# A change to a kernel

A Trainium2 kernel in Tile for eight cores. Each change is traced through the code before it is run; then its result is given, and at the end why.

## The inputs

From the reference program:

~~~python
kernel_name = 'mk_xattn_ffn_d1_seqx_r4_ef2cb3'
~~~

The reference program's inputs, by name, type and shape, before any split over the cores:

~~~text
x: bfloat16 [16, 256, 512]
fside_S2_0: bfloat16 [256]
ctx_2048: bfloat16 [16, 256, 512]
L0_xattn_k: bfloat16 [32, 512]
L0_ffn_gate_w: bfloat16 [64, 512]
L0_ffn_gate_up_proj: bfloat16 [64, 512, 384]
L0_ffn_down_proj: bfloat16 [64, 192, 512]
L0_ffn_shared_gate_w: bfloat16 [384, 512]
L0_ffn_shared_up_w: bfloat16 [384, 512]
L0_ffn_shared_down_w: bfloat16 [512, 384]
~~~

## The kernel

This version passes the check below.

~~~python
import concourse.bass as bass
from concourse import mybir
from concourse.masks import make_identity
F16 = mybir.dt.float16
BF = mybir.dt.bfloat16
F32 = mybir.dt.float32
I32 = mybir.dt.int32
U32 = mybir.dt.uint32
ALU = mybir.AluOpType
ACT = mybir.ActivationFunctionType
AX = mybir.AxisListType
MESH = ("core_a", "core_b", "hbm")
NB, NH, NI, L, P = 16, 4, 8, 512, 128
EPS = 1e-5
def input_shard_spec():
    return {
        "x": (None, MESH, None),
        "ctx_2048": (None, MESH, None),
        "fside_S2_0": (MESH,),
        "L0_xattn_k": (MESH, None),
        "L0_ffn_gate_up_proj": (MESH, None, None),
        "L0_ffn_down_proj": (MESH, None, None),
    }
def kernel(tc, ins, outs):
    nc = tc.nc
    out = outs[0]
    G8 = [list(range(8))]
    x_d, c_d, k_d, sk_d = ins["x"], ins["ctx_2048"], ins["L0_xattn_k"], ins["fside_S2_0"]
    gw_d = ins["L0_ffn_gate_w"]
    gu_d, dn_d = ins["L0_ffn_gate_up_proj"], ins["L0_ffn_down_proj"]
    sg_d, su_d, sd_d = ins["L0_ffn_shared_gate_w"], ins["L0_ffn_shared_up_w"], ins["L0_ffn_shared_down_w"]
    kp = nc.dram_tensor("kpad", [NH, 640], BF)
    agd = nc.dram_tensor("agd", [8, NH, P, L], F16)
    rsi = nc.dram_tensor("rsi", [4096 + 128, L], BF)
    from contextlib import ExitStack
    def rev(ap):
        return ap[:, ::-1]
    with ExitStack() as es:
        cst = es.enter_context(tc.sbuf_pool(name="cst", bufs=1))
        wk = es.enter_context(tc.sbuf_pool(name="wk", bufs=2))
        yp = es.enter_context(tc.sbuf_pool(name="yp", bufs=3))
        ps = es.enter_context(tc.psum_pool(name="ps", bufs=1))
        def pst(shape, dt, tag, bufs):
            return ps.tile(shape, dt, name=tag, tag=tag, bufs=bufs)
        zk = cst.tile([NH, 128], BF, name="zk")
        nc.gpsimd.memset(zk[:], 0.0)
        nc.gpsimd.dma_start(out=kp[:, 0:128], in_=zk[:])
        nc.scalar.dma_start(out=kp[:, 128:640], in_=k_d[:, :])
        x_sb = cst.tile([P, NH, L], BF, name="x_sb")
        c_sb = cst.tile([P, NH, L], BF, name="c_sb")
        T = cst.tile([P, NH, L], BF, name="T")
        kap = kp[:, :]
        skb = cst.tile([P, 32], BF, name="skb")
        gw = cst.tile([64, L], BF, name="gw")
        sgw = cst.tile([P, 3, L], BF, name="sgw")
        suw = cst.tile([P, 3, L], BF, name="suw")
        sdw = cst.tile([P, 4, 384], BF, name="sdw")
        wgu = cst.tile([P, 8, 4, 384], BF, name="wgu", tag="big")
        wdn = cst.tile([96, 8, 2, L], BF, name="wdn")
        for h in range(NH):
            nc.sync.dma_start(out=x_sb[:, h, :], in_=x_d[:, h * NI:(h + 1) * NI, :].rearrange("b i l -> i b l"))
            nc.sync.dma_start(out=c_sb[:, h, :], in_=c_d[:, h * NI:(h + 1) * NI, :].rearrange("b i l -> i b l"))
            if h == 0:
                nc.scalar.dma_start(out=T[:], in_=bass.AP(kap.tensor, 1, [[1, P], [640, NH], [1, L]]))
                nc.sync.dma_start(out=skb[:], in_=sk_d[:].unsqueeze(0).to_broadcast([P, 32]))
        nc.sync.dma_start(out=gw[:], in_=gw_d[:, :])
        nc.sync.dma_start(out=sgw[:], in_=sg_d[:, :].rearrange("(a p) f -> p a f", p=P))
        nc.sync.dma_start(out=suw[:], in_=su_d[:, :].rearrange("(a p) f -> p a f", p=P))
        nc.sync.dma_start(out=sdw[:], in_=sd_d[:, :].rearrange("(a p) f -> p a f", p=P))
        for e in range(8):
            nc.sync.dma_start(out=wgu[:, e], in_=gu_d[e].rearrange("(a p) f -> p a f", p=P))
            nc.sync.dma_start(out=wdn[:, e], in_=dn_d[e].rearrange("(a p) f -> p a f", p=96))
        zt = cst.tile([P, 4, L], BF, name="zt")
        nc.vector.memset(zt[:], 0.0)
        for q in range(8):
            nc.sync.dma_start(out=rsi[q * 512:(q + 1) * 512, :].rearrange("(p a) f -> p a f", a=4), in_=zt[:])
        idh = cst.tile([P, P], F16, name="idh")
        idb = cst.tile([P, P], BF, name="idb")
        make_identity(nc, idh[:])
        make_identity(nc, idb[:])
        E = cst.tile([P, NB], F16, name="E")
        with nc.allow_low_precision(reason="0/1 entries"):
            nc.vector.tensor_reduce(out=E[:], in_=idh[:].rearrange("p (i b) -> p b i", b=NB), axis=AX.X, op=ALU.add)
        Sel = cst.tile([P, 8 * 144], F16, name="Sel")
        nc.gpsimd.memset(Sel[:], 0.0)
        nc.vector.tensor_copy(Sel[:].rearrange("p (j x) -> p j x", x=144)[:, :, 0:NB], E[:].unsqueeze(1).to_broadcast([P, NI, NB]))
        Mi = cst.tile([P, NI], F32, name="Mi")
        nc.vector.tensor_reduce(out=Mi[:], in_=idh[:].rearrange("p (i b) -> p i b", b=NB), axis=AX.X, op=ALU.add)
        skm = cst.tile([P, NH, NI], F32, name="skm")
        nc.vector.tensor_tensor(out=skm[:], in0=skb[:].rearrange("p (h i) -> p h i", i=NI), in1=Mi[:].unsqueeze(1).to_broadcast([P, NH, NI]), op=ALU.mult)
        skp = cst.tile([P, NH], F32, name="skp")
        nc.vector.tensor_reduce(out=skp[:], in_=skm[:], axis=AX.X, op=ALU.add)
        Bo = cst.tile([P, NH, P], F16, name="Bo")
        for h in range(NH):
            nc.gpsimd.tensor_scalar(out=Bo[:, h, :].rearrange("p (j b) -> p j b", b=NB), in0=E[:].unsqueeze(1).to_broadcast([P, NI, NB]), scalar1=skp[:, h:h + 1], scalar2=None, op0=ALU.mult)
        U = cst.tile([P, P], BF, name="U")
        nc.gpsimd.memset(U[:], 1.0)
        nc.gpsimd.affine_select(out=U[:], in_=U[:], pattern=[[1, P]], compare_op=ALU.is_gt, fill=0.0, base=0, channel_multiplier=-1)
        io_s = cst.tile([P, P], F16, name="io_s")
        nc.gpsimd.iota(io_s[:], pattern=[[1, P]], base=0, channel_multiplier=0, allow_small_or_imprecise_dtypes=True)
        io_t = cst.tile([P, 32], F32, name="io_t")
        nc.gpsimd.iota(io_t[:], pattern=[[1, 32]], base=0, channel_multiplier=0, allow_small_or_imprecise_dtypes=True)
        io_p = cst.tile([P, 1], F32, name="io_p")
        nc.gpsimd.iota(io_p[:], pattern=[[1, 1]], base=0, channel_multiplier=1, allow_small_or_imprecise_dtypes=True)
        dump_p = cst.tile([P, 1], F32, name="dump_p")
        nc.gpsimd.iota(dump_p[:], pattern=[[1, 1]], base=4096, channel_multiplier=1, allow_small_or_imprecise_dtypes=True)
        pi = cst.tile([P, 1], I32, name="pi")
        nc.gpsimd.iota(pi[:], pattern=[[1, 1]], base=0, channel_multiplier=1)
        pr = cst.tile([P, 2], I32, name="pr")
        nc.vector.tensor_scalar(out=pr[:, 0:1], in0=pi[:], scalar1=7, scalar2=9, op0=ALU.bitwise_and, op1=ALU.logical_shift_left)
        nc.vector.tensor_scalar(out=pr[:, 1:2], in0=pi[:], scalar1=3, scalar2=None, op0=ALU.logical_shift_right)
        prf = cst.tile([P, 2], F32, name="prf")
        nc.vector.tensor_copy(prf[:], pr[:])
        rst = cst.tile([P, 8, 32], F16, name="rst")
        nc.vector.memset(rst[:], 1.0)
        nc.vector.memset(rst[:, :, 0:1], 0.0)
        RH = cst.tile([P, 8, 36], F16, name="RH")
        for e in range(8):
            nc.vector.tensor_copy(RH[:, e, 33:35], prf[:])
        nc.vector.memset(RH[:, :, 35:36], 1.0)
        mhalf = cst.tile([P, 1], F32, name="mhalf")
        nc.gpsimd.memset(mhalf[:], -0.5)
        gwT = cst.tile([P, 4, 64], BF, name="gwT")
        tp = pst([P, 4, 64], BF, "tp", 1)
        for f in range(4):
            nc.tensor.transpose(tp[:, f, :], gw[:, f * P:(f + 1) * P], idb[0:64, 0:64])
        nc.vector.tensor_copy(gwT[:], tp[:])
        WT_g = cst.tile([P, 4, 384], BF, name="WT_g")
        WT_u = cst.tile([P, 4, 384], BF, name="WT_u")
        WT_d = cst.tile([P, 3, L], BF, name="WT_d")
        def weight_T(k):
            src, dst, n, a = ((sgw, WT_g, 4, k), (suw, WT_u, 4, k - 3), (sdw, WT_d, 3, k - 6))[0 if k < 3 else 1 if k < 6 else 2]
            t = pst([P, n, P], BF, "tp", 1)
            for f in range(n):
                nc.tensor.transpose(t[:, f, :], src[:, a, f * P:(f + 1) * P], idb[:])
            nc.scalar.copy(dst[:, :, a * P:(a + 1) * P], t[:])
        xnT = cst.tile([P, 4, NH, P], F16, name="xnT")
        x2b = cst.tile([P, NH, L], BF, name="x2b")
        S = cst.tile([64, NB, NH, NI], BF, name="S")
        RT = cst.tile([P, 8, 32], BF, name="RT")
        rs_x = cst.tile([P, NH], F32, name="rs_x")
        mv_x = cst.tile([P, NH, 2], F32, name="mv_x")
        hid = cst.tile([P, 3, NH * P], F16, name="hid")
        vs, crs, ws, vcT, css, accs, xns, lgs, mxs, nms, exs, sms, rss, mvs, wts = ({} for _ in range(15))
        kvs, ys, yes, ycs = {}, {}, {}, {}
        def stats_x(h):
            st = wk.tile([P, 6], F32, name="stx")
            nc.vector.bn_stats(out=st[:], in_=x_sb[:, h, :])
            nc.vector.bn_aggr(out=mv_x[:, h, :], in_=st[:])
            nc.vector.tensor_scalar(out=rs_x[:, h:h + 1], in0=mv_x[:, h, 1:2], scalar1=EPS, scalar2=None, op0=ALU.add)
            nc.gpsimd.tensor_tensor(out=rs_x[:, h:h + 1], in0=rs_x[:, h:h + 1], in1=mhalf[:], op=ALU.pow)
        def prep(h):
            crs[h] = wk.tile([P, L], F16, name="cr")
            nc.gpsimd.tensor_copy(crs[h][:], c_sb[:, h, ::-1])
            vs[h] = wk.tile([P, L], F16, name="v")
            nc.vector.tensor_scalar(out=vs[h][:], in0=x_sb[:, h, ::-1], scalar1=mv_x[:, h, 0:1], scalar2=rs_x[:, h:h + 1], op0=ALU.subtract, op1=ALU.mult)
        def prep_w(h):
            ws[h] = wk.tile([P, L], F16, name="w_")
            nc.gpsimd.tensor_tensor(out=ws[h][:], in0=vs[h][:], in1=crs[h][:], op=ALU.mult)
        def prep_T(h):
            t = pst([P, 8, P], F16, "tp", 1)
            for m in range(4):
                nc.tensor.transpose(t[:, m, :], vs[h][:, (3 - m) * P:(4 - m) * P], idh[:])
            for m in range(4):
                nc.tensor.transpose(t[:, 4 + m, :], crs[h][:, (3 - m) * P:(4 - m) * P], idh[:])
            vcT[h] = wk.tile([P, 8, P], F16, name="vcT")
            nc.scalar.copy(vcT[h][:], t[:])
        def kv(s):
            h, g = divmod(s, 4)
            kvs[s] = yp.tile([P, 4, 2, P], F16, name="KV", bufs=4)
            for jj in range(2):
                j = g * 2 + jj
                va = vcT[h][:, 0:4, :].rearrange("p m (i b) -> p m i b", b=NB)
                ca = vcT[h][:, 4:8, j * 16:(j + 1) * 16].unsqueeze(2).to_broadcast([P, 4, NI, NB])
                nc.vector.tensor_tensor(out=kvs[s][:, :, jj, :].rearrange("p m (i b) -> p m i b", b=NB), in0=va, in1=ca, op=ALU.mult)
        def Y(s):
            h, g = divmod(s, 4)
            y = ys[s] = pst([P, 2, L], F32, "y", 2)
            for jj in range(2):
                for m in range(4):
                    nc.tensor.matmul(y[:, jj, m * P:], lhsT=kvs[s][:, m, jj, :], rhs=T[:, h, 0:L - m * P], start=(m == 0), stop=(m == 3), skip_group_check=True)
        def YE(s):
            yes[s] = yp.tile([P, 2, L], F16, name="ye")
            nc.scalar.copy(yes[s][:], ys[s][:])
        def YC(s):
            h, g = divmod(s, 4)
            ycs[s] = yp.tile([P, 2, L], F16, name="yc")
            nc.vector.tensor_tensor(out=ycs[s][:], in0=yes[s][:], in1=c_sb[:, h, :].unsqueeze(1).to_broadcast([P, 2, L]), op=ALU.mult)
        def SL(s):
            h, g = divmod(s, 4)
            if g == 0:
                accs[h] = pst([P, L], F32, "acc", 2)
                nc.tensor.matmul(accs[h][:], lhsT=idb[:], rhs=x_sb[:, h, :], start=True, stop=False)
            if g == 3:
                nc.tensor.matmul(accs[h][:], lhsT=idh[:], rhs=css[h][:], start=False, stop=False)
            for jj in range(2):
                j = g * 2 + jj
                nc.tensor.matmul(accs[h][:], lhsT=Sel[:, j * P:(j + 1) * P], rhs=ycs[s][:, jj, :], start=False, stop=(j == 7))
        def SP(h):
            sp_ = pst([P, L], F32, "sm", 1)
            nc.tensor.matmul(sp_[:], lhsT=Bo[:, h, :], rhs=ws[h][:], start=True, stop=True)
            lgs["sp"] = sp_
        def CS(h):
            css[h] = wk.tile([P, L], F16, name="cs")
            nc.vector.tensor_tensor(out=css[h][:], in0=lgs["sp"][:, ::-1], in1=c_sb[:, h, :], op=ALU.mult)
        def ln_a(h):
            st = wk.tile([P, 6], F32, name="bst")
            mvs[h] = wk.tile([P, 2], F32, name="bmv")
            rss[h] = wk.tile([P, 1], F32, name="brs")
            nc.vector.bn_stats(out=st[:], in_=accs[h][:])
            nc.vector.bn_aggr(out=mvs[h][:], in_=st[:])
            nc.vector.tensor_scalar(out=rss[h][:], in0=mvs[h][:, 1:2], scalar1=EPS, scalar2=None, op0=ALU.add)
            nc.gpsimd.tensor_tensor(out=rss[h][:], in0=rss[h][:], in1=mhalf[:], op=ALU.pow)
        n_ag = [0]
        def ln_b(h, cc):
            nb = wk.tile([P, 1], F32, name="nb")
            nc.vector.scalar_tensor_tensor(out=nb[:], in0=mvs[h][:, 0:1], scalar=-1.0, in1=rss[h][:], op0=ALU.mult, op1=ALU.mult)
            xns[h] = wk.tile([P, L], F16, name="xn")
            nc.scalar.activation(out=xns[h][:], in_=accs[h][:], func=ACT.Identity, bias=nb[:], scale=rss[h][:])
            n_ag[0] += cc.remote_dma_broadcast_einops(agd[:, h, :, :], xns[h][:], remote_sem=sem_ag, repeat="R p l -> S R p l")
            nc.scalar.copy(x2b[:, h, :], accs[h][:])
        def g_T(h):
            t3 = pst([P, 4, P], F16, "tp", 1)
            for m in range(4):
                nc.tensor.transpose(t3[:, m, :], xns[h][:, m * P:(m + 1) * P], idh[:])
            nc.scalar.copy(xnT[:, :, h, :], t3[:])
        def g_lg(h):
            lg = lgs[h] = pst([P, 64], F32, "sm", 1)
            for f in range(4):
                nc.tensor.matmul(lg[:], lhsT=xnT[:, f, h, :], rhs=gwT[:, f, :], start=(f == 0), stop=(f == 3))
            mxs[h] = wk.tile([P, 8], F32, name="mx")
            nc.vector.max(out=mxs[h][:], in_=lg[:])
            nms[h] = wk.tile([P, 1], F32, name="nm")
            nc.vector.tensor_scalar(out=nms[h][:], in0=mxs[h][:, 0:1], scalar1=-1.0, scalar2=None, op0=ALU.mult)
        def g_ex(h):
            exs[h] = wk.tile([P, 64], F32, name="ex")
            sms[h] = wk.tile([P, 1], F32, name="smx")
            nc.scalar.activation(out=exs[h][:], in_=lgs[h][:], func=ACT.Exp, bias=nms[h][:], scale=1.0, accum_out=sms[h][:])
        def g_wt(h):
            rc = wk.tile([P, 1], F32, name="rc")
            nc.vector.reciprocal(rc[:], sms[h][:])
            nc.vector.tensor_scalar(out=exs[h][:], in0=exs[h][:], scalar1=rc[:], scalar2=1e-30, op0=ALU.mult, op1=ALU.max)
            wts[h] = wk.tile([P, 64], BF, name="wt")
            nc.vector.scalar_tensor_tensor(out=wts[h][:], in0=lgs[h][:], scalar=mxs[h][:, 5:6], in1=exs[h][:], op0=ALU.is_ge, op1=ALU.mult)
        def g_S(h):
            t4 = pst([64, P], BF, "sm", 1)
            nc.tensor.transpose(t4[:], wts[h][:], idb[:])
            nc.vector.tensor_copy(S[:, :, h, :].rearrange("e b j -> e j b"), t4[:].rearrange("e (j b) -> e j b", b=NB))
        def sh_mm(dst, W, a, lo, hi):
            for f in range(4):
                nc.tensor.matmul(dst[:, lo:hi], lhsT=W[:, f, a * P:(a + 1) * P], rhs=xnT[:, f].rearrange("p h t -> p (h t)")[:, lo:hi], start=(f == 0), stop=(f == 3))
        with tc.collective(replica_groups=G8, shared_outs=[agd[:], RT[:]], sems=2) as cc:
            sem_ag, sem_rt = cc.sems
            with tc.manual_schedule(engines={mybir.EngineType.PE, mybir.EngineType.DVE, mybir.EngineType.Activation, mybir.EngineType.Pool}):
                stats_x(0)
                prep(0)
                prep_T(0)
                kv(0)
                stats_x(1)
                kv(1)
                prep_w(0)
                for s in range(16):
                    h, g = divmod(s, 4)
                    Y(s)
                    YE(s)
                    if s >= 2:
                        SL(s - 2)
                    if g == 0:
                        if h >= 1:
                            CS(h - 1)
                        if s >= 1:
                            YC(s - 1)
                        if h >= 2:
                            g_lg(h - 2)
                        if h + 1 < NH:
                            prep(h + 1)
                        if s + 2 < 16:
                            kv(s + 2)
                        if h >= 2:
                            g_ex(h - 2)
                        if h >= 1:
                            weight_T(2 * h - 2)
                    elif g == 1:
                        YC(s - 1)
                        if h >= 2:
                            g_wt(h - 2)
                        if h + 1 < NH:
                            prep_T(h + 1)
                            prep_w(h + 1)
                        if s + 2 < 16:
                            kv(s + 2)
                        if h < 2:
                            stats_x(h + 2)
                    elif g == 2:
                        if h >= 1:
                            ln_a(h - 1)
                        YC(s - 1)
                        if s + 2 < 16:
                            kv(s + 2)
                        if h >= 1:
                            ln_b(h - 1, cc)
                        if h >= 2:
                            g_S(h - 2)
                        if h >= 1:
                            weight_T(2 * h - 1)
                    else:
                        YC(s - 1)
                        if s + 2 < 16:
                            kv(s + 2)
                        if h >= 1:
                            g_T(h - 1)
                        SP(h)
                CS(3)
                YC(15)
                SL(14)
                SL(15)
                g_lg(2)
                g_ex(2)
                ln_a(3)
                g_wt(2)
                g_S(2)
                ln_b(3, cc)
                weight_T(6)
                weight_T(7)
                gu_p = pst([P, 2, L], F32, "y", 2)
                sh_mm(gu_p[:, 0, :], WT_g, 0, 0, 384)
                g_T(3)
                g_lg(3)
                sh_mm(gu_p[:, 1, :], WT_u, 0, 0, 384)
                g_ex(3)
                g_wt(3)
                g_S(3)
            n_rt = cc.remote_dma_broadcast_einops(RT[:], S[:].rearrange("e b h j -> e b (h j)"), remote_sem=sem_rt,
                                                  rearrange="R (S a) b t -> S (b R) a t")
            cc.wait_inc(sem_rt, n_rt, acquire=[RT[:]])
            cc.wait_inc(sem_ag, n_ag[0], acquire=[agd[:]])
        M = cst.tile([P, 8, 32], F16, name="M")
        nc.vector.tensor_scalar(out=M[:], in0=RT[:], scalar1=0.0, scalar2=None, op0=ALU.is_gt)
        C = cst.tile([P, 8, 32], F16, name="C")
        nc.vector.tensor_tensor_scan(out=C[:].rearrange("p e t -> p (e t)"), data0=rst[:].rearrange("p e t -> p (e t)"),
                                     data1=M[:].rearrange("p e t -> p (e t)"), initial=0.0, op0=ALU.mult, op1=ALU.add)
        tot = cst.tile([P, 8], BF, name="tot")
        nc.vector.tensor_copy(tot[:], C[:, :, 31])
        nc.vector.tensor_copy(RH[:, :, 0:32], C[:])
        bp = pst([P, 8], F32, "sm", 1)
        nc.tensor.matmul(bp[:], lhsT=U[:], rhs=tot[:], start=True, stop=True)
        bs = cst.tile([P, 8], F32, name="bs")
        nc.vector.tensor_copy(bs[:], bp[:])
        en = cst.tile([P, 8], F32, name="en")
        nc.vector.tensor_tensor(out=en[:], in0=bs[:], in1=tot[:], op=ALU.add)
        nc.vector.tensor_scalar(out=RH[:, :, 32], in0=bs[:], scalar1=128.0, scalar2=None, op0=ALU.min)
        oh = cst.tile([P, 8, P], F16, name="oh")
        oa = cst.tile([P, 8, P], F16, name="oa")
        Gp = pst([P, 8, 36], F32, "acc", 2)
        Wp = pst([P, 8, 32], F32, "acc", 2)
        for e in range(8):
            nc.vector.tensor_scalar(out=oa[:, e, :], in0=io_s[:], scalar1=bs[:, e:e + 1], scalar2=None, op0=ALU.is_ge)
            nc.vector.scalar_tensor_tensor(out=oh[:, e, :], in0=io_s[:], scalar=en[:, e:e + 1], in1=oa[:, e, :], op0=ALU.is_lt, op1=ALU.mult)
            nc.tensor.matmul(Gp[:, e, :], lhsT=oh[:, e, :], rhs=RH[:, e, :], start=True, stop=True)
            nc.tensor.matmul(Wp[:, e, :], lhsT=oh[:, e, :], rhs=RT[:, e, :], start=True, stop=True)
        Gs = cst.tile([P, 8, 4], F32, name="Gs")
        nc.vector.tensor_copy(Gs[:], Gp[:, :, 32:36])
        r0 = cst.tile([P, 8], F32, name="r0")
        nc.vector.tensor_scalar(out=r0[:], in0=Gs[:, :, 0], scalar1=-1.0, scalar2=io_p[:], op0=ALU.mult, op1=ALU.add)
        cm = cst.tile([P, 8, 32], F32, name="cm")
        nc.vector.tensor_tensor(out=cm[:], in0=Gp[:, :, 0:32], in1=r0[:].unsqueeze(2).to_broadcast([P, 8, 32]), op=ALU.is_le)
        u_ = cst.tile([P, 8], F32, name="u_")
        nc.vector.tensor_reduce(out=u_[:], in_=cm[:], axis=AX.X, op=ALU.add)
        row = cst.tile([P, 8], F32, name="row")
        nc.vector.scalar_tensor_tensor(out=row[:], in0=u_[:], scalar=16.0, in1=Gs[:, :, 1], op0=ALU.mult, op1=ALU.add)
        nc.vector.tensor_tensor(out=row[:], in0=row[:], in1=Gs[:, :, 2], op=ALU.add)
        gi = cst.tile([P, 8], I32, name="gi")
        nc.vector.tensor_copy(gi[:], row[:])
        sr = cst.tile([P, 8], F32, name="sr")
        nc.vector.scalar_tensor_tensor(out=sr[:], in0=row[:], scalar=dump_p[:], in1=Gs[:, :, 3], op0=ALU.subtract, op1=ALU.mult)
        si = cst.tile([P, 8], I32, name="si")
        nc.vector.tensor_scalar(out=si[:], in0=sr[:], scalar1=dump_p[:], scalar2=None, op0=ALU.add)
        eq = cst.tile([P, 8, 32], F32, name="eq")
        nc.vector.tensor_tensor(out=eq[:], in0=io_t[:].unsqueeze(1).to_broadcast([P, 8, 32]), in1=u_[:].unsqueeze(2).to_broadcast([P, 8, 32]), op=ALU.is_equal)
        nc.vector.tensor_tensor(out=eq[:], in0=Wp[:], in1=eq[:], op=ALU.mult)
        ww = cst.tile([P, 8], F32, name="ww")
        nc.vector.tensor_reduce(out=ww[:], in_=eq[:], axis=AX.X, op=ALU.add)
        giu, siu = gi[:].bitcast(U32), si[:].bitcast(U32)
        agf = agd[:].rearrange("r h p l -> (r h p) l")
        gx = cst.tile([P, 8, L], F16, name="gx")
        for e in range(8):
            nc.gpsimd.indirect_dma_start(out=gx[:, e, :], out_offset=None, in_=agf,
                                         in_offset=bass.IndirectOffsetOnAxis(ap=giu[:, e:e + 1], axis=0))
        weight_T(8)
        weight_T(9)
        for a in range(3):
            if a > 0:
                gu_p = pst([P, 2, L], F32, "y", 2)
                sh_mm(gu_p[:, 0, :], WT_g, a, 0, 512)
                sh_mm(gu_p[:, 1, :], WT_u, a, 0, 512)
            else:
                sh_mm(gu_p[:, 0, :], WT_g, a, 384, 512)
                sh_mm(gu_p[:, 1, :], WT_u, a, 384, 512)
            sg = wk.tile([P, 512], F16, name="sg")
            nc.scalar.activation(out=sg[:], in_=gu_p[:, 0, :], func=ACT.Silu)
            nc.vector.tensor_tensor(out=hid[:, a, :], in0=gu_p[:, 1, :], in1=sg[:], op=ALU.mult)
        base_o = cst.tile([P, NH, L], F32, name="base_o", tag="Td")
        for h in range(NH):
            o = pst([P, L], F32, "y", 2)
            for a in range(3):
                nc.tensor.matmul(o[:], lhsT=hid[:, a, h * P:(h + 1) * P], rhs=WT_d[:, a, :], start=(a == 0), stop=False)
            nc.tensor.matmul(o[:], lhsT=idb[:], rhs=x2b[:, h, :], start=False, stop=True)
            nc.scalar.copy(base_o[:, h, :], o[:])
        for e in range(8):
            t = pst([P, 4, P], F16, "tp", 1)
            for f in range(4):
                nc.tensor.transpose(t[:, f, :], gx[:, e, f * P:(f + 1) * P], idh[:])
            gxT = wk.tile([P, 4, P], F16, name="gxT")
            nc.vector.tensor_copy(gxT[:], t[:])
            gu = pst([96, 4, P], F32, "y", 2)
            for a in range(4):
                for f in range(4):
                    nc.tensor.matmul(gu[:, a, :], lhsT=wgu[:, e, f, a * 96:(a + 1) * 96], rhs=gxT[:, f, :], start=(f == 0), stop=(f == 3))
            sl = wk.tile([96, 2, P], F16, name="sl")
            nc.scalar.activation(out=sl[:], in_=gu[:, 0:2, :], func=ACT.Silu)
            hd = wk.tile([96, 2, P], F16, name="hd")
            nc.vector.tensor_tensor(out=hd[:], in0=gu[:, 2:4, :], in1=sl[:], op=ALU.mult)
            eo = pst([P, L], F32, "y", 2)
            for a in range(2):
                nc.tensor.matmul(eo[:], lhsT=hd[:, a, :], rhs=wdn[:, e, a, :], start=(a == 0), stop=(a == 1))
            eb = yp.tile([P, L], BF, name="eb")
            nc.scalar.activation(out=eb[:], in_=eo[:], func=ACT.Copy, scale=ww[:, e:e + 1])
            nc.gpsimd.indirect_dma_start(out=rsi[:, :], out_offset=bass.IndirectOffsetOnAxis(ap=siu[:, e:e + 1], axis=0),
                                         in_=eb[:], in_offset=None, compute_op=ALU.add)
        rout = cst.tile([P, NH, L], BF, name="rout")
        with tc.collective(replica_groups=G8, shared_outs=[rout[:]], shared_ins=[rsi[:]], sems=1) as cc:
            (s1,) = cc.sems
            n1 = cc.remote_dma_broadcast_einops(rout[:], rsi[0:4096, :], remote_sem=s1, reduce="R (S h p) n -> S p h n", op=ALU.add, sizes={"h": 4})
            cc.wait_inc(s1, n1, acquire=[rout[:]], acquire_for_writing=[rsi[:]])
        fin = cst.tile([P, NH, L], BF, name="fin")
        for h in range(NH):
            nc.vector.tensor_tensor(out=fin[:, h], in0=base_o[:, h], in1=rout[:, h], op=ALU.add)
        fall = cst.tile([P, 8, NH, L], BF, name="fall", tag="big")
        with tc.collective(replica_groups=G8, shared_outs=[fall[:]], sems=1) as cc:
            (s1,) = cc.sems
            n1 = cc.remote_dma_broadcast_einops(fall[:], fin[:], remote_sem=s1, repeat="R p h l -> S p R h l")
            cc.wait_inc(s1, n1, acquire=[fall[:]])
        ov = out[:, :, :].rearrange("b (rh j) l -> j b rh l", j=NI)
        for j in range(NI):
            eng = nc.sync if j % 2 else nc.scalar
            eng.dma_start(out=ov[j], in_=fall[j * 16:(j + 1) * 16].rearrange("p r h l -> p (r h) l"))
~~~

## The check

Each version is built for the chip and then run in the instruction-level simulator with its race detector on. The run must end, and the outputs must be finite and agree with the reference within bounds. A version can fail by a data race, a semaphore race, a deadlock, NaN or inf, wrong values, a read of memory that it has not written, or a refusal by the build. The simulator fills memory that was never written with NaN and refuses most reads of bytes that still belong to an earlier tile. Tile gives a tile its slot at its first write; tiles of one tag take their slots in the order in which the code first writes them, while other ready work may be reordered; a deadlock over slots is found when the kernel is built.

## Change 1, to the kernel above

~~~diff
--- before.py
+++ after.py
@@ -1,5 +1,6 @@
 import concourse.bass as bass
 from concourse import mybir
+from concourse.libnrt import PhysicalAddress, get_dma_mask_from_physical, logical_to_physical_core_id
 from concourse.masks import make_identity
 F16 = mybir.dt.float16
 BF = mybir.dt.bfloat16
@@ -33,6 +34,7 @@
     agd = nc.dram_tensor("agd", [8, NH, P, L], F16)
     rsi = nc.dram_tensor("rsi", [4096 + 128, L], BF)
     from contextlib import ExitStack
+    pid = nc.partition_id()
     def rev(ap):
         return ap[:, ::-1]
     with ExitStack() as es:
@@ -55,7 +57,7 @@
         sgw = cst.tile([P, 3, L], BF, name="sgw")
         suw = cst.tile([P, 3, L], BF, name="suw")
         sdw = cst.tile([P, 4, 384], BF, name="sdw")
-        wgu = cst.tile([P, 8, 4, 384], BF, name="wgu", tag="big")
+        wgus = [cst.tile([P, 4, 4, 384], BF, name="wgu%d" % q, tag="big%d" % q) for q in range(2)]
         wdn = cst.tile([96, 8, 2, L], BF, name="wdn")
         for h in range(NH):
             nc.sync.dma_start(out=x_sb[:, h, :], in_=x_d[:, h * NI:(h + 1) * NI, :].rearrange("b i l -> i b l"))
@@ -68,7 +70,7 @@
         nc.sync.dma_start(out=suw[:], in_=su_d[:, :].rearrange("(a p) f -> p a f", p=P))
         nc.sync.dma_start(out=sdw[:], in_=sd_d[:, :].rearrange("(a p) f -> p a f", p=P))
         for e in range(8):
-            nc.sync.dma_start(out=wgu[:, e], in_=gu_d[e].rearrange("(a p) f -> p a f", p=P))
+            nc.sync.dma_start(out=wgus[e // 4][:, e % 4], in_=gu_d[e].rearrange("(a p) f -> p a f", p=P))
             nc.sync.dma_start(out=wdn[:, e], in_=dn_d[e].rearrange("(a p) f -> p a f", p=96))
         zt = cst.tile([P, 4, L], BF, name="zt")
         nc.vector.memset(zt[:], 0.0)
@@ -93,9 +95,12 @@
         Bo = cst.tile([P, NH, P], F16, name="Bo")
         for h in range(NH):
             nc.gpsimd.tensor_scalar(out=Bo[:, h, :].rearrange("p (j b) -> p j b", b=NB), in0=E[:].unsqueeze(1).to_broadcast([P, NI, NB]), scalar1=skp[:, h:h + 1], scalar2=None, op0=ALU.mult)
-        U = cst.tile([P, P], BF, name="U")
+        U = cst.tile([P, P], F16, name="U")
         nc.gpsimd.memset(U[:], 1.0)
         nc.gpsimd.affine_select(out=U[:], in_=U[:], pattern=[[1, P]], compare_op=ALU.is_gt, fill=0.0, base=0, channel_multiplier=-1)
+        Ui = cst.tile([P, P], F16, name="Ui")
+        nc.gpsimd.memset(Ui[:], 1.0)
+        nc.gpsimd.affine_select(out=Ui[:], in_=Ui[:], pattern=[[1, P]], compare_op=ALU.is_ge, fill=0.0, base=0, channel_multiplier=-1)
         io_s = cst.tile([P, P], F16, name="io_s")
         nc.gpsimd.iota(io_s[:], pattern=[[1, P]], base=0, channel_multiplier=0, allow_small_or_imprecise_dtypes=True)
         io_t = cst.tile([P, 32], F32, name="io_t")
@@ -114,7 +119,7 @@
         rst = cst.tile([P, 8, 32], F16, name="rst")
         nc.vector.memset(rst[:], 1.0)
         nc.vector.memset(rst[:, :, 0:1], 0.0)
-        RH = cst.tile([P, 8, 36], F16, name="RH")
+        RH = cst.tile([P, 8, 68], F16, name="RH")
         for e in range(8):
             nc.vector.tensor_copy(RH[:, e, 33:35], prf[:])
         nc.vector.memset(RH[:, :, 35:36], 1.0)
@@ -128,12 +133,17 @@
         WT_g = cst.tile([P, 4, 384], BF, name="WT_g")
         WT_u = cst.tile([P, 4, 384], BF, name="WT_u")
         WT_d = cst.tile([P, 3, L], BF, name="WT_d")
-        def weight_T(k):
-            src, dst, n, a = ((sgw, WT_g, 4, k), (suw, WT_u, 4, k - 3), (sdw, WT_d, 3, k - 6))[0 if k < 3 else 1 if k < 6 else 2]
-            t = pst([P, n, P], BF, "tp", 1)
-            for f in range(n):
-                nc.tensor.transpose(t[:, f, :], src[:, a, f * P:(f + 1) * P], idb[:])
-            nc.scalar.copy(dst[:, :, a * P:(a + 1) * P], t[:])
+        def weight_T(blocks):
+            t = pst([P, 8, P], BF, "y", 2)
+            q = 0
+            for src, dst, n, a in blocks:
+                for f in range(n):
+                    nc.tensor.transpose(t[:, q + f, :], src[:, a, f * P:(f + 1) * P], idb[:])
+                q += n
+            q = 0
+            for src, dst, n, a in blocks:
+                nc.scalar.copy(dst[:, :, a * P:(a + 1) * P], t[:, q:q + n, :])
+                q += n
         xnT = cst.tile([P, 4, NH, P], F16, name="xnT")
         x2b = cst.tile([P, NH, L], BF, name="x2b")
         S = cst.tile([64, NB, NH, NI], BF, name="S")
@@ -278,8 +288,6 @@
                             kv(s + 2)
                         if h >= 2:
                             g_ex(h - 2)
-                        if h >= 1:
-                            weight_T(2 * h - 2)
                     elif g == 1:
                         YC(s - 1)
                         if h >= 2:
@@ -301,8 +309,6 @@
                             ln_b(h - 1, cc)
                         if h >= 2:
                             g_S(h - 2)
-                        if h >= 1:
-                            weight_T(2 * h - 1)
                     else:
                         YC(s - 1)
                         if s + 2 < 16:
@@ -312,94 +318,103 @@
                         SP(h)
                 CS(3)
                 YC(15)
+                g_lg(2)
+                weight_T([(sgw, WT_g, 4, 0), (sgw, WT_g, 4, 1)])
                 SL(14)
+                g_ex(2)
                 SL(15)
-                g_lg(2)
-                g_ex(2)
                 ln_a(3)
                 g_wt(2)
+                weight_T([(suw, WT_u, 4, 0), (suw, WT_u, 4, 1)])
                 g_S(2)
                 ln_b(3, cc)
-                weight_T(6)
-                weight_T(7)
                 gu_p = pst([P, 2, L], F32, "y", 2)
                 sh_mm(gu_p[:, 0, :], WT_g, 0, 0, 384)
                 g_T(3)
+                sh_mm(gu_p[:, 1, :], WT_u, 0, 0, 256)
                 g_lg(3)
-                sh_mm(gu_p[:, 1, :], WT_u, 0, 0, 384)
                 g_ex(3)
                 g_wt(3)
+                weight_T([(sgw, WT_g, 4, 2), (suw, WT_u, 4, 2)])
                 g_S(3)
             n_rt = cc.remote_dma_broadcast_einops(RT[:], S[:].rearrange("e b h j -> e b (h j)"), remote_sem=sem_rt,
                                                   rearrange="R (S a) b t -> S (b R) a t")
             cc.wait_inc(sem_rt, n_rt, acquire=[RT[:]])
             cc.wait_inc(sem_ag, n_ag[0], acquire=[agd[:]])
         M = cst.tile([P, 8, 32], F16, name="M")
-        nc.vector.tensor_scalar(out=M[:], in0=RT[:], scalar1=0.0, scalar2=None, op0=ALU.is_gt)
         C = cst.tile([P, 8, 32], F16, name="C")
-        nc.vector.tensor_tensor_scan(out=C[:].rearrange("p e t -> p (e t)"), data0=rst[:].rearrange("p e t -> p (e t)"),
-                                     data1=M[:].rearrange("p e t -> p (e t)"), initial=0.0, op0=ALU.mult, op1=ALU.add)
-        tot = cst.tile([P, 8], BF, name="tot")
-        nc.vector.tensor_copy(tot[:], C[:, :, 31])
-        nc.vector.tensor_copy(RH[:, :, 0:32], C[:])
-        bp = pst([P, 8], F32, "sm", 1)
-        nc.tensor.matmul(bp[:], lhsT=U[:], rhs=tot[:], start=True, stop=True)
-        bs = cst.tile([P, 8], F32, name="bs")
-        nc.vector.tensor_copy(bs[:], bp[:])
-        en = cst.tile([P, 8], F32, name="en")
-        nc.vector.tensor_tensor(out=en[:], in0=bs[:], in1=tot[:], op=ALU.add)
-        nc.vector.tensor_scalar(out=RH[:, :, 32], in0=bs[:], scalar1=128.0, scalar2=None, op0=ALU.min)
-        oh = cst.tile([P, 8, P], F16, name="oh")
-        oa = cst.tile([P, 8, P], F16, name="oa")
-        Gp = pst([P, 8, 36], F32, "acc", 2)
-        Wp = pst([P, 8, 32], F32, "acc", 2)
-        for e in range(8):
-            nc.vector.tensor_scalar(out=oa[:, e, :], in0=io_s[:], scalar1=bs[:, e:e + 1], scalar2=None, op0=ALU.is_ge)
-            nc.vector.scalar_tensor_tensor(out=oh[:, e, :], in0=io_s[:], scalar=en[:, e:e + 1], in1=oa[:, e, :], op0=ALU.is_lt, op1=ALU.mult)
-            nc.tensor.matmul(Gp[:, e, :], lhsT=oh[:, e, :], rhs=RH[:, e, :], start=True, stop=True)
-            nc.tensor.matmul(Wp[:, e, :], lhsT=oh[:, e, :], rhs=RT[:, e, :], start=True, stop=True)
+        ge = cst.tile([P, 2, 8, P], F16, name="ge")
+        be = cst.tile([P, 2, 8], F16, name="be")
+        RHn = cst.tile([P, 8, 68], F16, name="RHn")
         Gs = cst.tile([P, 8, 4], F32, name="Gs")
-        nc.vector.tensor_copy(Gs[:], Gp[:, :, 32:36])
         r0 = cst.tile([P, 8], F32, name="r0")
-        nc.vector.tensor_scalar(out=r0[:], in0=Gs[:, :, 0], scalar1=-1.0, scalar2=io_p[:], op0=ALU.mult, op1=ALU.add)
         cm = cst.tile([P, 8, 32], F32, name="cm")
-        nc.vector.tensor_tensor(out=cm[:], in0=Gp[:, :, 0:32], in1=r0[:].unsqueeze(2).to_broadcast([P, 8, 32]), op=ALU.is_le)
+        eq = cst.tile([P, 8, 32], F32, name="eq")
         u_ = cst.tile([P, 8], F32, name="u_")
-        nc.vector.tensor_reduce(out=u_[:], in_=cm[:], axis=AX.X, op=ALU.add)
         row = cst.tile([P, 8], F32, name="row")
-        nc.vector.scalar_tensor_tensor(out=row[:], in0=u_[:], scalar=16.0, in1=Gs[:, :, 1], op0=ALU.mult, op1=ALU.add)
-        nc.vector.tensor_tensor(out=row[:], in0=row[:], in1=Gs[:, :, 2], op=ALU.add)
         gi = cst.tile([P, 8], I32, name="gi")
-        nc.vector.tensor_copy(gi[:], row[:])
         sr = cst.tile([P, 8], F32, name="sr")
-        nc.vector.scalar_tensor_tensor(out=sr[:], in0=row[:], scalar=dump_p[:], in1=Gs[:, :, 3], op0=ALU.subtract, op1=ALU.mult)
         si = cst.tile([P, 8], I32, name="si")
-        nc.vector.tensor_scalar(out=si[:], in0=sr[:], scalar1=dump_p[:], scalar2=None, op0=ALU.add)
-        eq = cst.tile([P, 8, 32], F32, name="eq")
-        nc.vector.tensor_tensor(out=eq[:], in0=io_t[:].unsqueeze(1).to_broadcast([P, 8, 32]), in1=u_[:].unsqueeze(2).to_broadcast([P, 8, 32]), op=ALU.is_equal)
-        nc.vector.tensor_tensor(out=eq[:], in0=Wp[:], in1=eq[:], op=ALU.mult)
         ww = cst.tile([P, 8], F32, name="ww")
-        nc.vector.tensor_reduce(out=ww[:], in_=eq[:], axis=AX.X, op=ALU.add)
+        gx = cst.tile([P, 8, L], F16, name="gx")
+        base_o = cst.tile([P, NH, L], F32, name="base_o", tag="Td")
         giu, siu = gi[:].bitcast(U32), si[:].bitcast(U32)
         agf = agd[:].rearrange("r h p l -> (r h p) l")
-        gx = cst.tile([P, 8, L], F16, name="gx")
-        for e in range(8):
-            nc.gpsimd.indirect_dma_start(out=gx[:, e, :], out_offset=None, in_=agf,
-                                         in_offset=bass.IndirectOffsetOnAxis(ap=giu[:, e:e + 1], axis=0))
-        weight_T(8)
-        weight_T(9)
-        for a in range(3):
-            if a > 0:
-                gu_p = pst([P, 2, L], F32, "y", 2)
-                sh_mm(gu_p[:, 0, :], WT_g, a, 0, 512)
-                sh_mm(gu_p[:, 1, :], WT_u, a, 0, 512)
-            else:
-                sh_mm(gu_p[:, 0, :], WT_g, a, 384, 512)
-                sh_mm(gu_p[:, 1, :], WT_u, a, 384, 512)
+        HV = (slice(0, 4), slice(4, 8))
+        def sh_act(a, gu_p):
             sg = wk.tile([P, 512], F16, name="sg")
             nc.scalar.activation(out=sg[:], in_=gu_p[:, 0, :], func=ACT.Silu)
             nc.vector.tensor_tensor(out=hid[:, a, :], in0=gu_p[:, 1, :], in1=sg[:], op=ALU.mult)
-        base_o = cst.tile([P, NH, L], F32, name="base_o", tag="Td")
+        with tc.manual_schedule(engines={mybir.EngineType.PE, mybir.EngineType.DVE, mybir.EngineType.Activation, mybir.EngineType.Pool}):
+            sh_mm(gu_p[:, 0, :], WT_g, 0, 384, 512)
+            sh_mm(gu_p[:, 1, :], WT_u, 0, 256, 512)
+            sh_act(0, gu_p)
+            nc.vector.tensor_scalar(out=M[:], in0=RT[:], scalar1=0.0, scalar2=None, op0=ALU.is_gt)
+            nc.vector.tensor_tensor_scan(out=C[:].rearrange("p e t -> p (e t)"), data0=rst[:].rearrange("p e t -> p (e t)"), data1=M[:].rearrange("p e t -> p (e t)"), initial=0.0, op0=ALU.mult, op1=ALU.add)
+            nc.scalar.copy(RH[:, :, 36:68], RT[:])
+            nc.scalar.copy(RH[:, :, 0:32], C[:])
+            gu1 = pst([P, 2, L], F32, "y", 2)
+            sh_mm(gu1[:, 0, :], WT_g, 1, 0, 512)
+            sh_mm(gu1[:, 1, :], WT_u, 1, 0, 512)
+            bp = pst([P, 2, 8], F32, "sm", 1)
+            nc.tensor.matmul(bp[:, 0, :], lhsT=U[:], rhs=C[:, :, 31], start=True, stop=True)
+            nc.tensor.matmul(bp[:, 1, :], lhsT=Ui[:], rhs=C[:, :, 31], start=True, stop=True)
+            nc.vector.tensor_scalar(out=be[:], in0=bp[:], scalar1=255.0, scalar2=None, op0=ALU.min)
+            nc.vector.tensor_copy(RH[:, :, 32], be[:, 0, :])
+            nc.scalar.mul(RHn[:], RH[:], -1.0)
+            sh_act(1, gu1)
+            Gp = []
+            for q in range(2):
+                for w in range(2):
+                    nc.vector.tensor_tensor(out=ge[:, w, HV[q], :], in0=io_s[:].unsqueeze(1).to_broadcast([P, 4, P]), in1=be[:, w, HV[q]].unsqueeze(2).to_broadcast([P, 4, P]), op=ALU.is_ge)
+                Gp.append(pst([P, 4, 68], F32, "acc", 2))
+                for e in range(4):
+                    nc.tensor.matmul(Gp[q][:, e, :], lhsT=ge[:, 0, q * 4 + e, :], rhs=RH[:, q * 4 + e, :], start=True, stop=False)
+                    nc.tensor.matmul(Gp[q][:, e, :], lhsT=ge[:, 1, q * 4 + e, :], rhs=RHn[:, q * 4 + e, :], start=False, stop=True)
+            def each(f):
+                for q in range(2):
+                    f(q, HV[q])
+            each(lambda q, v: nc.vector.tensor_scalar(out=r0[:, v], in0=Gp[q][:, :, 32], scalar1=-1.0, scalar2=io_p[:], op0=ALU.mult, op1=ALU.add))
+            each(lambda q, v: nc.vector.tensor_tensor(out=cm[:, v], in0=Gp[q][:, :, 0:32], in1=r0[:, v].unsqueeze(2).to_broadcast([P, 4, 32]), op=ALU.is_le))
+            each(lambda q, v: nc.vector.tensor_copy(Gs[:, v], Gp[q][:, :, 32:36]))
+            each(lambda q, v: nc.vector.tensor_reduce(out=u_[:, v], in_=cm[:, v], axis=AX.X, op=ALU.add))
+            each(lambda q, v: nc.vector.scalar_tensor_tensor(out=row[:, v], in0=u_[:, v], scalar=16.0, in1=Gs[:, v, 1], op0=ALU.mult, op1=ALU.add))
+            each(lambda q, v: nc.vector.tensor_tensor(out=gi[:, v], in0=row[:, v], in1=Gs[:, v, 2], op=ALU.add))
+            for e in range(8):
+                nc.gpsimd.indirect_dma_start(out=gx[:, e, :], out_offset=None, in_=agf,
+                                             in_offset=bass.IndirectOffsetOnAxis(ap=giu[:, e:e + 1], axis=0))
+            nc.vector.tensor_tensor(out=row[:], in0=row[:], in1=Gs[:, :, 2], op=ALU.add)
+            nc.vector.scalar_tensor_tensor(out=sr[:], in0=row[:], scalar=dump_p[:], in1=Gs[:, :, 3], op0=ALU.subtract, op1=ALU.mult)
+            nc.vector.tensor_scalar(out=si[:], in0=sr[:], scalar1=dump_p[:], scalar2=None, op0=ALU.add)
+            each(lambda q, v: nc.vector.tensor_tensor(out=eq[:, v], in0=io_t[:].unsqueeze(1).to_broadcast([P, 4, 32]), in1=u_[:, v].unsqueeze(2).to_broadcast([P, 4, 32]), op=ALU.is_equal))
+            each(lambda q, v: nc.vector.tensor_tensor(out=eq[:, v], in0=Gp[q][:, :, 36:68], in1=eq[:, v], op=ALU.mult))
+            each(lambda q, v: nc.vector.tensor_reduce(out=ww[:, v], in_=eq[:, v], axis=AX.X, op=ALU.add))
+            weight_T([(sdw, WT_d, 3, 0), (sdw, WT_d, 3, 1)])
+            weight_T([(sdw, WT_d, 3, 2), (sdw, WT_d, 3, 3)])
+            gu2 = pst([P, 2, L], F32, "y", 2)
+            sh_mm(gu2[:, 0, :], WT_g, 2, 0, 512)
+            sh_mm(gu2[:, 1, :], WT_u, 2, 0, 512)
+            sh_act(2, gu2)
         for h in range(NH):
             o = pst([P, L], F32, "y", 2)
             for a in range(3):
@@ -415,7 +430,7 @@
             gu = pst([96, 4, P], F32, "y", 2)
             for a in range(4):
                 for f in range(4):
-                    nc.tensor.matmul(gu[:, a, :], lhsT=wgu[:, e, f, a * 96:(a + 1) * 96], rhs=gxT[:, f, :], start=(f == 0), stop=(f == 3))
+                    nc.tensor.matmul(gu[:, a, :], lhsT=wgus[e // 4][:, e % 4, f, a * 96:(a + 1) * 96], rhs=gxT[:, f, :], start=(f == 0), stop=(f == 3))
             sl = wk.tile([96, 2, P], F16, name="sl")
             nc.scalar.activation(out=sl[:], in_=gu[:, 0:2, :], func=ACT.Silu)
             hd = wk.tile([96, 2, P], F16, name="hd")
@@ -435,12 +450,22 @@
         fin = cst.tile([P, NH, L], BF, name="fin")
         for h in range(NH):
             nc.vector.tensor_tensor(out=fin[:, h], in0=base_o[:, h], in1=rout[:, h], op=ALU.add)
-        fall = cst.tile([P, 8, NH, L], BF, name="fall", tag="big")
-        with tc.collective(replica_groups=G8, shared_outs=[fall[:]], sems=1) as cc:
-            (s1,) = cc.sems
-            n1 = cc.remote_dma_broadcast_einops(fall[:], fin[:], remote_sem=s1, repeat="R p h l -> S p R h l")
-            cc.wait_inc(s1, n1, acquire=[fall[:]])
-        ov = out[:, :, :].rearrange("b (rh j) l -> j b rh l", j=NI)
-        for j in range(NI):
-            eng = nc.sync if j % 2 else nc.scalar
-            eng.dma_start(out=ov[j], in_=fall[j * 16:(j + 1) * 16].rearrange("p r h l -> p (r h) l"))
+        falls = [cst.tile([P, 8, 2, L], BF, name="fall%d" % q, tag="big%d" % q) for q in range(2)]
+        with tc.collective(replica_groups=G8, shared_outs=[f[:] for f in falls], sems=2) as cc:
+            for arm in tc.SwitchCoreId([mybir.EngineType.Pool], n=512):
+                rank = arm.logical % 8
+                phys = [logical_to_physical_core_id(arm.logical - rank + r, arm.node_id_4, trn_type="TRN2") for r in range(8)]
+                pa = PhysicalAddress.from_phys(phys[0], node_id=arm.node_id_4)
+                for q in range(2):
+                    cc.remote_dma(falls[q][:, rank], fin[:, 2 * q:2 * q + 2], remote_sem=cc.sems[q], pid=pa.pnc, routing_id=pa.rid,
+                                  dma_engine_mask=get_dma_mask_from_physical(arm.pa.phys, phys[0]))
+                if rank == 0:
+                    total = sum(bin(get_dma_mask_from_physical(p, phys[0])).count("1") for p in phys)
+                    for q in range(2):
+                        cc.wait_inc(cc.sems[q], total, acquire=[falls[q][:]])
+        with tc.If(pid == 0):
+            for q in range(2):
+                for j in range(NI):
+                    eng = nc.sync if j % 2 else nc.scalar
+                    ov = out[:, :, :].rearrange("b (r q h j) l -> q j b r h l", j=NI, h=2, q=2)
+                    eng.dma_start(out=ov[q, j], in_=falls[q][j * 16:(j + 1) * 16])
~~~

### Trace

1. Hunks in order.
 - Imports of `PhysicalAddress`, `get_dma_mask_from_physical`, `logical_to_physical_core_id`; `pid = nc.partition_id()`.
 - `wgu` is split into `wgus[0..1]`, tags `big0`, `big1`, with matching loads.
 - `U` becomes F16; `Ui` is new; `RH` widens from 36 to 68 columns.
 - `weight_T` takes block lists and uses PSUM tag `y` instead of `tp`; its calls in the 16-step loop go away and three reappear in the tail; `g_lg(2)` and `g_ex(2)` move earlier.
 - The routing block is rewritten inside a second `manual_schedule`: `be`, `ge`, `RHn`, two `Gp` tiles on `acc`, `bp` [P,2,8] on `sm`. The shared expert is interleaved with it.
 - The expert loop indexes `wgus[e // 4][:, e % 4]`.
 - The last gather sends only to rank 0, in two halves with two semaphores; the output DMAs sit under `tc.If(pid == 0)`.

2. Space. `wgus` tiles are 4·4·384·2 = 12288 B and `falls` tiles 8·2·512·2 = 16384 B, so the two tags hold 32 KiB together, as the old `fall` did. `oh` plus `oa` were 4096 B and `ge` is 2·8·128·2 = 4096 B. `Ui` adds 256 B, `RH` 512 B, `RHn` 1088 B. Growth is about 2 KiB, against which no space fault is visible. PSUM: `tp` 1 bank, `y` 2×2 banks, `acc` 2, `sm` 1, total 8. `weight_T`'s [P,8,P] BF is 2048 B and fits inside a `y` slot; `Gp` is 4·68·4 = 1088 B, one bank.

3. Can the `y` slots deadlock in the manual order? Writes in order: Y(14) in A, Y(15) in B, first `weight_T` in A after YE(14), second in B after YE(15), `gu_p` in A after the first pair of ACT copies, third in B after the second pair. Then `gu1` takes B after the third, the first `sdw` pair takes A after `sh_act(0, gu_p)`, the second takes B after `sh_act(1, gu1)`, and `gu2` takes A. Every release comes earlier in program order than the write needing it, and `sh_act(0)` and `sh_act(1)` are both issued before the `sdw` transposes. No cycle.

4. Does the tail order hang across PE, DVE and ACT? `g_lg(2)` needs `sm` freed by `CS(3)`, which follows SP(3) on PE; it reads `xnT` of h=2 from `g_T(2)` at s=15. `SL(15)` needs `css[3]` and `ycs[15]`, both on DVE ahead of the `g_lg(2)` max. `g_ex(2)` on ACT precedes `g_wt(2)`, which follows `ln_a(3)`, which needs `SL(15)`; PE reaches `SL(15)` without needing `g_wt`. `g_S(2)` then takes `sm` after `g_wt(2)` has read `lgs[2]`. `g_lg(3)` takes it after `g_S(2)`'s copy. Closed.

5. Is each transposed weight written before it is read? `WT_g` blocks 0 and 1 and `WT_u` blocks 0 and 1 come before `gu_p`; block 2 of both comes in the third call. `WT_d` blocks 0..3 come in two calls of 3+3 transposes, within 8. `sh_mm` covers `gu_p[:,0]` with 0:384 and 384:512, and `gu_p[:,1]` with 0:256 and 256:512. The later `start=True` clears bits in that bank, not data, by the Trainium skill's page on PSUM. The earlier groups were already finished, so their sums stay. Column 384 onward needs h=3, filled by `g_T(3)`.

6. Are all `RH` columns written before `RHn` is formed? 0:32 from C, 32 from `be`, 33:35 from `prf`, 35 from the memset, 36:68 from RT. All 68 precede `nc.scalar.mul(RHn[:], RH[:], -1.0)`. Its wait runs through `be`, `bp` and PE; PE needs `gu1`'s slot before `bp`, and that was freed by earlier ACT copies. No circular wait.

7. Is the difference of steps still a one-hot? For a partition with base 3 and count 2, `U` (col > row) gives 3 and `Ui` (col ≥ row) gives 5. `ge[0]` is 1 for s ≥ 3 and `ge[1]` for s ≥ 5; subtraction leaves s=3,4. Clipping at 255 is exact in F16, and every `io_s` is at most 127. With count 0 the two matmuls cancel. For an empty slot past the total, all columns become 0: u=32, gi=512, in range; Gs[3]=0 sends `si` to `dump_p`; `io_t` never equals 32, so ww=0.

8. Does cancellation spoil the numbers? `prf` reaches 3584; 128·3584 = 458752 is below 2^24, so integer columns are exact in fp32 and `cm` compares exact values. RT weights in F16 keep bf16's mantissa except for tiny ones, whose contribution is negligible; prefix sums of at most 128 leave an error near 1e-5. M is still taken from the bf16 RT, so tiny positive weights stay counted. No wrong value here.

9. PSUM groups: for each e, `ge[0]` has `start=True` and `ge[1]` follows at once with `start=False`, so no other `start` falls inside the group. The VectorE reads of `Gp` each have one PSUM tensor input; `bp` likewise. GpSimd reads none of them. Legal.

10. Gather indices: `gi` = u·16 + Gs1 + Gs2, written before the indirect loads; `row` later gains Gs2 for `si`. Values equal the old ones. The gathers follow the `agd` acquire.

11. Final send. Each arm writes `falls[q][:, rank]` [P,2,L] from `fin[:, 2*q:2*q+2]`, so shapes match. Distinct ranks fill distinct slices, all eight at core 0. Each half has its own semaphore, so could one half's increments meet the other's wait? No: `cc.sems[q]` separates them. `total` sums set mask bits over the eight senders, itself included, which fits one increment per participating engine as the skill's DMA page describes. The internals of `remote_dma` are not printed.

12. Might senders overwrite `wgus` on core 0 while its PE still reads? `falls` is listed in `shared_outs`, as `fall` was over `wgu`; the readiness handshake of the collective is not printed. Nothing printed bypasses it: the sends use `cc.remote_dma` and the tile tags are the same mechanism.

13. Output order: old row = (r·4+h4)·8+j. New row = r·32+q·16+h·8+j with h4 = 2q+h, identical. `ov[q, j]` is [16,8,2,512], as is `falls[q][j*16:(j+1)*16]`. Partitions stay on dim 0. Reads on core 0 follow the acquire of both halves; other cores skip the block and never read their unwritten `falls`.

14. Do cores 1..7 leaving `out` unwritten matter? The printed check does not say from which cores outputs are collected. It is the largest open point; a gather to rank 0 is consistent only with one core's output being compared.

15. No trace step reached a fault. The riskiest new access is the read of `falls` on core 0, closed by `cc.wait_inc(cc.sems[q], total, acquire=[falls[q][:]])`. The forecast is a pass, with the single-core output and the hand-made count as residual risks.

Verdict before the run: it passes the check (chance of passing: 75 in 100).

### Result

The version passed the check.

## Why change 1 passed

A near version read memory that it had not written, or went out of bounds:

~~~text
concourse.bass_interp.WorkerFailure: Worker process crashed during simulation: 2 (exit code 1), 3 (exit code 1), 4 (exit code 1), 5 (exit code 1), 6 (exit code 1), 7 (exit code 1), 8 (exit code 1)
Worker 2 raised RuntimeError: Attempt to read data for sbuf tensor fall0_1323 (id: 220) accessed memory that's potentially conflicting with
- wgu0_118 (line 59, id: 15)
(The other workers' errors are in this exception's `raised`, and on stderr.)
~~~

From that version to this one:

~~~diff
--- before.py
+++ after.py
@@ -35,4 +35,5 @@
     rsi = nc.dram_tensor("rsi", [4096 + 128, L], BF)
     from contextlib import ExitStack
+    pid = nc.partition_id()
     def rev(ap):
         return ap[:, ::-1]
@@ -463,7 +464,8 @@
                     for q in range(2):
                         cc.wait_inc(cc.sems[q], total, acquire=[falls[q][:]])
-        for q in range(2):
-            for j in range(NI):
-                eng = nc.sync if j % 2 else nc.scalar
-                ov = out[:, :, :].rearrange("b (r q h j) l -> q j b r h l", j=NI, h=2, q=2)
-                eng.dma_start(out=ov[q, j], in_=falls[q][j * 16:(j + 1) * 16])
+        with tc.If(pid == 0):
+            for q in range(2):
+                for j in range(NI):
+                    eng = nc.sync if j % 2 else nc.scalar
+                    ov = out[:, :, :].rearrange("b (r q h j) l -> q j b r h l", j=NI, h=2, q=2)
+                    eng.dma_start(out=ov[q, j], in_=falls[q][j * 16:(j + 1) * 16])
~~~

The place most likely to break was the read of `falls` on cores other than core 0. Every arm sends to `phys[0]` only, so only core 0's `falls` is filled. On the other cores the bytes under tags `big0` and `big1` still belong to `wgus`, and no `wait_inc` is announced outside `if rank == 0`. The join after the arms pads the count on those cores up to core 0's total, so it does not hold their later reads back until data arrives.

The line that keeps it right is `with tc.If(pid == 0):` around the output DMAs: only core 0 executes reads of `falls`. There the reads depend on `cc.wait_inc(cc.sems[q], total, acquire=[falls[q][:]])`. The `wait_inc` itself holds no engine; the later reads of the acquired buffers wait for the count.

The near version lacked `pid` and that `If`. Its workers 2 to 8 crashed, seven of eight, and worker 2's message says a read of `fall0` met memory of `wgu0`: a core that received nothing read its slot while it still held the gate/up weights. The rule that a read of another tile's bytes is refused comes from the stated check and the message. In the kernel before the change, `repeat="R p h l -> S p R h l"` pushed to every core, so each one's `fall` was filled before its unconditional output DMAs.

The trace in hindsight. The forecast was right. Step 13 decided it: "other cores skip the block and never read their unwritten `falls`", with step 11 for core 0's slices and separate semaphores.

Step 7's count-0 cancellation, step 8's 128·3584 = 458752 below 2^24 and step 2's 12288 B, 16384 B and 1088 B recount correctly.

Steps 11 and 12 rested on left-out internals of `remote_dma` and of the collective's readiness signal, and step 14 left open which cores' outputs are compared. The pass settles these for the simulated check: the count was met, no race with the `wgus` reads was reported, and output from core 0 alone sufficed. It settles nothing about a chip.

To carry over. When a gather to all cores becomes a send to one, check that every later read of a destination that nothing else writes is confined to the receiving core and waits there on its counts; elsewhere the slot still holds its earlier tile or was never written.
